# A change to a kernel

A Trainium2 kernel in Tile for eight cores. Each change is traced through the code before it is run; then its result is given, and at the end why.

## The inputs

From the reference program:

~~~python
kernel_name = 'mk_conv_attn_hybrid_d2_conv_nchw384_r4_2e5aeb'
~~~

The reference program's inputs, by name, type and shape, before any split over the cores:

~~~text
x: bfloat16 [32, 96, 32, 32]
L0_conv_qkv_w: bfloat16 [96, 288]
L0_conv_proj_w: bfloat16 [96, 96]
L0_conv_proj_b: bfloat16 [96]
L0_conv_ln_g: bfloat16 [96]
L0_conv_ln_b: bfloat16 [96]
L0_conv_fc1_w: bfloat16 [96, 384]
L0_conv_fc1_b: bfloat16 [384]
L0_conv_fc2_w: bfloat16 [384, 96]
L0_conv_fc2_b: bfloat16 [96]
L1_attn_Wk: bfloat16 [96, 96]
L1_attn_Wq: bfloat16 [96, 96]
L1_attn_Wv: bfloat16 [96, 96]
L1_attn_Wp: bfloat16 [96, 96]
L1_attn_bp: bfloat16 [96]
L1_ffn_W1: bfloat16 [384, 96]
L1_ffn_b1: bfloat16 [384]
L1_ffn_W2: bfloat16 [96, 384]
L1_ffn_b2: bfloat16 [96]
~~~

## The kernel

This version passes the check below.

~~~python
import math
import concourse.bass as bass
from concourse import mybir
from concourse.masks import make_identity
AF = mybir.ActivationFunctionType
ALU = mybir.AluOpType
AX = mybir.AxisListType
BF = mybir.dt.bfloat16
F32 = mybir.dt.float32
ET = mybir.EngineType
C = 96
L = 1024
NW = 4
G8 = [list(range(8))]
EXPSET = "natural_log_exp_and_others"
def input_shard_spec():
    return {}
def blocks(nc, t, bs, val, dtype_fill=0.0):
    n = t.shape[1] // bs
    nc.gpsimd.memset(t, val)
    v = t.rearrange("p (n b) -> p n b", b=bs)
    nc.gpsimd.affine_select(out=v, in_=v, pattern=[[-bs, n], [0, bs]], compare_op=ALU.is_ge, fill=0.0, base=0, channel_multiplier=1)
    nc.gpsimd.affine_select(out=v, in_=v, pattern=[[bs, n], [0, bs]], compare_op=ALU.is_ge, fill=0.0, base=bs - 1, channel_multiplier=-1)
def bins():
    return [
        [(0, 0, 512)],
        [(0, 512, 512)],
        [(1, 128, 512)],
        [(2, 256, 512)],
        [(1, 640, 384), (3, 384, 128)],
        [(2, 768, 256), (6, 768, 256)],
        [(3, 512, 512)],
        [(4, 512, 512)],
        [(5, 640, 384), (7, 896, 128)],
    ]
def kernel(tc, ins, outs):
    nc = tc.nc
    out = outs[0]
    pid = nc.sync.partition_id()
    with (
        tc.sbuf_pool(name="cst", bufs=1) as cst,
        tc.sbuf_pool(name="wk", bufs=2) as wk,
        tc.sbuf_pool(name="w1", bufs=1) as w1,
        tc.sbuf_pool(name="sm", bufs=3) as sm,
        tc.sbuf_pool(name="pt", bufs=6) as ptp,
        tc.psum_pool(name="mp", bufs=3) as mp,
        tc.psum_pool(name="sp", bufs=2) as sp,
        tc.psum_pool(name="op", bufs=1) as opp,
        tc.manual_schedule(engines={ET.Activation, ET.PE, ET.DVE, ET.Pool}),
    ):
        K = Kern(tc, nc, ins, out, pid, cst, wk, w1, sm, ptp, mp, sp, opp)
        K.build()
class Kern:
    def __init__(self, tc, nc, ins, out, pid, cst, wk, w1, sm, ptp, mp, sp, opp):
        self.__dict__.update(locals())
        self.S = {}
    def mtile(self, shape, dt=F32):
        t = self.mp.tile([128, 512] if dt == F32 else [128, 1024], dt, name="mps", tag="m")
        return t
    def consts0(self):
        nc, cst, ins = self.nc, self.cst, self.ins
        self.x = []
        xv = ins["x"].rearrange("b c h w -> b c (h w)")
        for w in range(NW):
            t = cst.tile([C, L], BF, name=f"x{w}")
            self.x.append(t)
        nc.sync.dma_start(self.x[0][:], xv[bass.ds(self.pid, 1)].rearrange("b c f -> (b c) f"))
        def load(name, shape, src, eng=nc.sync):
            t = cst.tile(shape, BF, name=name)
            eng.dma_start(t[:], src)
            return t
        self.qkvw = load("qkvw", [C, 288], ins["L0_conv_qkv_w"][:, :])
        self.fc1w = load("fc1w", [C, 384], ins["L0_conv_fc1_w"][:, :], nc.gpsimd)
        self.fc2w = load("fc2w", [128, 3, C], ins["L0_conv_fc2_w"].rearrange("(k p) c -> p k c", p=128), nc.gpsimd)
        self.projw = load("projw", [C, C], ins["L0_conv_proj_w"][:, :], nc.gpsimd)
        vecs = cst.tile([C, 8], BF, name="vecs")
        for i, n in enumerate(["L0_conv_ln_g", "L0_conv_ln_b", "L0_conv_fc2_b", "L0_conv_proj_b", "L1_attn_bp", "L1_ffn_b2"]):
            nc.gpsimd.dma_start(vecs[:, i : i + 1], ins[n].rearrange("(c o) -> c o", o=1))
        self.fc1b = load("fc1b", [128, 3], ins["L0_conv_fc1_b"].rearrange("(k p) -> p k", p=128), nc.gpsimd)
        self.vecs = vecs
        for w in range(1, NW):
            nc.sync.dma_start(self.x[w][:], xv[bass.ds(self.pid + 8 * w, 1)].rearrange("b c f -> (b c) f"))
        wqkv = cst.tile([C, 3, C], BF, name="wqkv")
        for i, n in enumerate(["L1_attn_Wq", "L1_attn_Wk", "L1_attn_Wv"]):
            nc.sync.dma_start(wqkv[:, i, :], ins[n][:, :])
        self.wqkv = wqkv
        self.wp = load("wp", [C, C], ins["L1_attn_Wp"][:, :])
        self.w1r = load("w1r", [76, 5, C], ins["L1_ffn_W1"][0:380, :].rearrange("(g r) c -> r g c", g=5))
        self.w2r = load("w2r", [C, 384], ins["L1_ffn_W2"][:, :])
        self.w1c = cst.tile([97, 384], BF, name="w1c")
        nc.vector.memset(self.w1c[:], 0.0)
        nc.sync.dma_start(self.w1c[96:97, :], ins["L1_ffn_b1"].rearrange("(o n) -> o n", o=1))
        self.ident = cst.tile([128, 128], BF, name="ident")
        make_identity(nc, self.ident[:])
        self.gnm = cst.tile([C, C], F32, name="gnm")
        blocks(nc, self.gnm[:], 3, 1.0 / 3)
        self.hm = cst.tile([C, C], F32, name="hm")
        blocks(nc, self.hm[:], 12, 2.0 / math.pi)
        self.onec = cst.tile([128, 1], BF, name="onec")
        nc.vector.memset(self.onec[:], 1.0)
        self.cen = cst.tile([C, C], F32, name="cen")
        nc.gpsimd.memset(self.cen[:], -1.0 / C)
        nc.gpsimd.affine_select(out=self.cen[:], in_=self.cen[:], pattern=[[-1, C]], compare_op=ALU.not_equal, fill=1.0 - 1.0 / C, base=0, channel_multiplier=1)
    def consts1(self):
        nc, cst = self.nc, self.cst
        V = nc.vector
        vf = cst.tile([C, 8], F32, name="vf")
        V.tensor_copy(vf[:, 0:6], self.vecs[:, 0:6])
        self.vf = vf
        fc1g = cst.tile([C, 384], F32, name="fc1g")
        V.tensor_scalar(fc1g[:], self.fc1w[:], vf[:, 0:1], None, ALU.mult)
        p = self.mtile(None)
        nc.tensor.matmul(p[:C, 0:384], self.cen[:], fc1g[:], start=True, stop=True)
        self.fc1c = cst.tile([C, 384], BF, name="fc1c")
        V.tensor_copy(self.fc1c[:], p[:C, 0:384])
        p = self.mtile(None)
        for k in range(3):
            nc.tensor.matmul(p[:, k : k + 1], self.fc1w[:, 128 * k : 128 * k + 128], self.vecs[:, 1:2], start=True, stop=True, skip_group_check=True)
        nc.tensor.matmul(p[:C, 4:5], self.projw[:], self.vecs[:, 2:3], start=True, stop=True, skip_group_check=True)
        self.fb = cst.tile([128, 4], F32, name="fb")
        V.tensor_tensor(self.fb[:, 0:3], p[:, 0:3], self.fc1b[:], ALU.add)
        self.b0 = cst.tile([C, 1], F32, name="b0")
        V.tensor_tensor(self.b0[:], p[:C, 4:5], vf[:, 3:4], ALU.add)
        p = self.mtile(None, BF)
        nc.tensor.transpose(p[:C, 0:C], self.qkvw[:, 0:C], self.ident[:C, :C])
        self.wqT = cst.tile([C, C], BF, name="wqT")
        V.tensor_copy(self.wqT[:], p[:C, 0:C])
        p = self.mtile(None, BF)
        for k in range(3):
            nc.tensor.transpose(p[:C, 128 * k : 128 * k + 128], self.fc2w[:, k, :], self.ident[:])
        f2T = cst.tile([C, 384], BF, name="f2T")
        V.tensor_copy(f2T[:], p[:C, 0:384])
        p = self.mtile(None)
        for k in range(3):
            nc.tensor.matmul(p[:, C * k : C * k + C], f2T[:, 128 * k : 128 * k + 128], self.projw[:], start=True, stop=True, skip_group_check=True)
        self.w2p = cst.tile([128, 3, C], BF, name="w2p")
        V.tensor_copy(self.w2p[:].rearrange("p a b -> p (a b)"), p[:, 0:288])
    def consts2(self):
        nc, cst = self.nc, self.cst
        V = nc.vector
        wf = cst.tile([C, 288], F32, name="wf")
        V.tensor_copy(wf[:], self.wqkv[:].rearrange("p a b -> p (a b)"))
        p = self.mtile(None)
        nc.tensor.matmul(p[:C, 0:288], self.cen[:], wf[:], start=True, stop=True)
        self.wpad = cst.tile([C, 2, 2, 6, 32], BF, name="wpad")
        nc.gpsimd.memset(self.wpad[:].rearrange("p a b c d -> p (a b c d)"), 0.0)
        for a in range(2):
            for r in range(2):
                V.tensor_copy(self.wpad[:, a, r, :, 16 * r : 16 * r + 16], p[:C, 96 * a : 96 * a + 96].rearrange("p (j d) -> p j d", d=16))
        self.wv = cst.tile([C, C], BF, name="wv")
        V.tensor_copy(self.wv[:], p[:C, 192:288])
        pm = cst.tile([C, C], F32, name="pm")
        blocks(nc, pm[:], 16, 1.0)
        self.hsel = cst.tile([C, 6], F32, name="hsel")
        V.tensor_reduce(self.hsel[:], pm[:].rearrange("p (h d) -> p h d", d=16), AX.X, ALU.max)
        self.vp = []
        for i in range(2):
            t = cst.tile([128, 48, 17], BF, name=f"vp{i}")
            nc.gpsimd.memset(t[:].rearrange("p a b -> p (a b)"), 1.0)
            self.vp.append(t)
    def consts3(self):
        nc, cst = self.nc, self.cst
        V = nc.vector
        self.identf = cst.tile([128, 128], F32, name="identf")
        V.tensor_copy(self.identf[:], self.ident[:])
        rs = cst.tile([76, 5], F32, name="rs")
        V.tensor_reduce(rs[:], self.w1r[:], AX.X, ALU.add)
        o76 = cst.tile([76, 76], F32, name="o76")
        nc.gpsimd.memset(o76[:], -1.0 / (76 * 96))
        p = self.mtile(None)
        nc.tensor.matmul(p[:76, 0:5], o76[:], rs[:], start=True, stop=True)
        nm = cst.tile([76, 5], F32, name="nm")
        V.tensor_copy(nm[:], p[:76, 0:5])
        s1 = cst.tile([76, 5, C], BF, name="s1")
        for g in range(5):
            nc.scalar.activation(s1[:, g, :], self.w1r[:, g, :], AF.Sign, bias=nm[:, g : g + 1])
        cm = cst.tile([76, 5], F32, name="cm")
        V.tensor_reduce(cm[:], s1[:], AX.X, ALU.add)
        V.tensor_scalar(cm[:], cm[:], 1.0 / C, None, ALU.mult)
        s1c = cst.tile([76, 5, C], BF, name="s1c")
        V.tensor_tensor(s1c[:], s1[:], cm[:].unsqueeze(2).broadcast_to([76, 5, C]), ALU.subtract)
        p = self.mtile(None, BF)
        for g in range(5):
            nc.tensor.transpose(p[:C, 76 * g : 76 * g + 76], s1c[:, g, :], self.ident[:76, :76])
        V.tensor_copy(self.w1c[0:C, 0:380], p[:C, 0:380])
        yield
        rs2 = cst.tile([C, 1], F32, name="rs2")
        V.tensor_reduce(rs2[:], self.w2r[:], AX.X, ALU.add)
        b19 = cst.tile([C, C], F32, name="b19")
        nc.gpsimd.memset(b19[:, 95:96], 0.0)
        blocks(nc, b19[:, 0:95], 19, -1.0 / (19 * 384))
        p = self.mtile(None)
        nc.tensor.matmul(p[:C, 0:1], b19[:], rs2[:], start=True, stop=True)
        nm2 = cst.tile([C, 1], F32, name="nm2")
        V.tensor_copy(nm2[:], p[:C, 0:1])
        s2 = cst.tile([C, 384], BF, name="s2")
        nc.scalar.activation(s2[:], self.w2r[:], AF.Sign, bias=nm2[:])
        self.w2t = cst.tile([128, 3, C], BF, name="w2t")
        p = self.mtile(None, BF)
        for k in range(3):
            nc.tensor.transpose(p[:, C * k : C * k + C], s2[:, 128 * k : 128 * k + 128], self.ident[:C, :C])
        V.tensor_copy(self.w2t[:].rearrange("p a b -> p (a b)"), p[:, 0:288])
        nc.vector.memset(self.w2t[:, :, 95:96], 0.0)
        yield
        self.ones_f = cst.tile([1, 128], F32, name="ones_f")
        V.memset(self.ones_f[:], 1.0)
        self.tn2 = []
        for w in range(NW):
            t = cst.tile([97, L], BF, name=f"tn2_{w}")
            nc.gpsimd.memset(t[96:97, :], 1.0)
            self.tn2.append(t)
        gm = cst.tile([32, 32], F32, name="gm")
        nc.gpsimd.memset(gm[:, 30:32], 0.0)
        blocks(nc, gm[:, 0:30], 6, 1.0)
        gd = nc.dram_tensor("gmask_d", [32, 32], F32)
        nc.sync.dma_start(gd[:, :], gm[:])
        self.gmask = cst.tile([128, 4, 32], F32, name="gmask")
        gv = gd[:, :].rearrange("(w c) n -> c w n", c=8)
        nc.sync.dma_start(self.gmask[:], gv[bass.ds(self.pid, 1)].broadcast_to([128, 4, 32]))
        self.valid = cst.tile([128, 4], F32, name="valid")
        V.tensor_reduce(self.valid[:], self.gmask[:], AX.X, ALU.max)
        self.G = []
        for i in range(2):
            t = cst.tile([1, 32], F32, name=f"G{i}")
            V.memset(t[:], 0.0)
            self.G.append(t)
        yield
    def lnstats(self, src, eps, dst, mode):
        nc, sm, wk = self.nc, self.sm, self.wk
        V = nc.vector
        sq = wk.tile([C, L], BF, name="lnsq", tag="lnsq")
        eng = V if mode == 0 else nc.gpsimd
        for n in range(2):
            sl = slice(512 * n, 512 * n + 512)
            eng.tensor_tensor(sq[:, sl], src[:, sl], src[:, sl], ALU.mult)
        yield
        if mode:
            yield
        p = self.mtile(None)
        for i in range(8):
            nc.tensor.matmul(p[:, i : i + 1], src[:, 128 * i : 128 * i + 128], self.onec[:C, :], start=True, stop=True, skip_group_check=True)
        for i in range(8):
            nc.tensor.matmul(p[:, 8 + i : 9 + i], sq[:, 128 * i : 128 * i + 128], self.onec[:C, :], start=True, stop=True, skip_group_check=True)
        m = sm.tile([128, 16], F32, name="lnm", tag="lnm")
        V.tensor_scalar(m[:], p[:, 0:16], 1.0 / C, None, ALU.mult)
        var = sm.tile([128, 8], F32, name="lnv", tag="lnv")
        V.tensor_tensor(var[:], m[:, 0:8], m[:, 0:8], ALU.mult)
        V.tensor_tensor(var[:], m[:, 8:16], var[:], ALU.subtract)
        V.tensor_scalar(var[:], var[:], 0.0, eps, ALU.max, ALU.add)
        yield
        lv = sm.tile([128, 8], F32, name="lnl", tag="lnl")
        nc.scalar.activation(lv[:], var[:], AF.Ln)
        r = sm.tile([128, 8], BF, name="lnr", tag="lnr")
        nc.scalar.activation(r[:], lv[:], AF.Exp, scale=-0.5)
        if mode:
            self.nd = getattr(self, "nd", 0) + 1
            rd = nc.dram_tensor(f"rstd{self.nd}", [1, L], BF)
            nc.sync.dma_start(rd[:, :].rearrange("o (i p) -> p (o i)", p=128), r[:])
            bc = wk.tile([C, L], BF, name="lnbc", tag="lnbc")
            nc.sync.dma_start(bc[:], rd[:, :].broadcast_to([C, L]))
            for _ in range(4):
                yield
            V.tensor_tensor(dst[0:C, :], src[:], bc[:], ALU.mult)
            yield
            return
        yield
        for n in range(2):
            p = self.mtile(None)
            for i in range(4):
                j = 4 * n + i
                nc.tensor.matmul(p[:C, 128 * i : 128 * i + 128], r[:, j : j + 1].broadcast_to([128, C]), self.ident[:], start=True, stop=True, skip_group_check=True)
            V.tensor_tensor(dst[0:C, 512 * n : 512 * n + 512], src[:, 512 * n : 512 * n + 512], p[:C, :], ALU.mult)
            yield
    def gn(self, w):
        nc, sm = self.nc, self.sm
        V = nc.vector
        x = self.x[w]
        st = sm.tile([C, 2, 6], F32, name="gst", tag="gst")
        for n in range(2):
            V.bn_stats(st[:, n, :], x[:, 512 * n : 512 * n + 512])
        mv = sm.tile([C, 2], F32, name="gmv", tag="gmv")
        V.bn_aggr(mv[:], st[:].rearrange("p a b -> p (a b)"))
        V.scalar_tensor_tensor(mv[:, 1:2], mv[:, 0:1], mv[:, 0:1], mv[:, 1:2], ALU.mult, ALU.add)
        yield
        p = self.mtile(None)
        nc.tensor.matmul(p[:C, 0:2], self.gnm[:], mv[:], start=True, stop=True)
        g = sm.tile([C, 2], F32, name="gg", tag="gg")
        V.tensor_copy(g[:], p[:C, 0:2])
        nv = sm.tile([C, 1], F32, name="gnv", tag="gnv")
        V.scalar_tensor_tensor(nv[:], g[:, 0:1], g[:, 0:1], g[:, 1:2], ALU.mult, ALU.subtract)
        V.tensor_scalar(nv[:], nv[:], -1.0, 0.0, ALU.mult, ALU.max)
        V.tensor_scalar(nv[:], nv[:], 1e-5, None, ALU.add)
        yield
        lv = sm.tile([C, 1], F32, name="glv", tag="glv")
        nc.scalar.activation(lv[:], nv[:], AF.Ln)
        r = sm.tile([C, 1], F32, name="gr", tag="gr")
        nc.scalar.activation(r[:], lv[:], AF.Exp, scale=-0.5)
        xs = self.wk.tile([C, L], BF, name="xs", tag="xs")
        V.tensor_scalar(xs[:], x[:], g[:, 0:1], r[:], ALU.subtract, ALU.mult)
        self.S["xs", w] = xs
        yield
    def l0a(self, w):
        nc, sm, wk = self.nc, self.sm, self.wk
        V, P = nc.vector, nc.gpsimd
        xs = self.S["xs", w]
        qkv = self.w1.tile([128, 8, 288], BF, name="qkv", tag="qkv")
        for i in range(8):
            p = self.mtile(None)
            nc.tensor.matmul(p[:, 0:288], xs[:, 128 * i : 128 * i + 128], self.qkvw[:], start=True, stop=True)
            V.tensor_copy(qkv[:, i, :], p[:, 0:288])
            if i % 2:
                yield
        sq = self.w1.tile([128, 8, 192], BF, name="sqk", tag="sqk")
        for h in range(2):
            P.tensor_tensor(sq[:, 4 * h : 4 * h + 4, :], qkv[:, 4 * h : 4 * h + 4, 0:192], qkv[:, 4 * h : 4 * h + 4, 0:192], ALU.mult)
        yield
        n2 = sm.tile([128, 8, 16], F32, name="n2", tag="n2")
        for h in range(2):
            V.tensor_reduce(n2[:, 4 * h : 4 * h + 4, :], sq[:, 4 * h : 4 * h + 4, :].rearrange("p t (h d) -> p (t h) d", d=12), AX.X, ALU.add)
        yield
        ln = sm.tile([128, 8, 16], F32, name="nln", tag="nln")
        nc.scalar.activation(ln[:], n2[:], AF.Ln)
        qn = sm.tile([128, 8, 8], F32, name="qn", tag="qn")
        rk = sm.tile([128, 8, 8], F32, name="rk", tag="rk")
        nc.scalar.activation(rk[:], ln[:, :, 8:16], AF.Exp, scale=-0.5)
        nc.scalar.activation(qn[:], ln[:, :, 0:8], AF.Exp, scale=0.5)
        yield
        kn = self.w1.tile([128, 8, C], BF, name="kn", tag="kn")
        vq = self.w1.tile([128, 8, C], BF, name="vq", tag="vq")
        def bc(t):
            return t[:].unsqueeze(3).broadcast_to([128, 8, 8, 12])
        for t, src, r in ((kn, qkv[:, :, 96:192], rk), (vq, qkv[:, :, 192:288], qn)):
            for i in range(0, 8, 4):
                P.tensor_tensor(
                    t[:, i : i + 4, :].rearrange("p t (h d) -> p (t h) d", d=12),
                    src[:, i : i + 4, :].rearrange("p t (h d) -> p t h d", d=12),
                    r[:, i : i + 4, :].unsqueeze(3).broadcast_to([128, 4, 8, 12]),
                    ALU.mult,
                )
        yield
        p = self.mtile(None)
        for i in range(8):
            nc.tensor.matmul(p[:C, 0:C], kn[:, i, :], qkv[:, i, 192:288], start=(i == 0), stop=(i == 7))
        abd = sm.tile([C, C], BF, name="abd", tag="abd")
        V.tensor_tensor(abd[:], p[:C, 0:C], self.hm[:], ALU.mult)
        p = self.mtile(None)
        nc.tensor.matmul(p[:C, 0:C], self.wqT[:], abd[:], start=True, stop=True)
        M = sm.tile([C, C], BF, name="Mq", tag="Mq")
        V.tensor_copy(M[:], p[:C, 0:C])
        yield
        o = self.w1.tile([128, 8, C], BF, name="o0", tag="o0")
        osq = self.w1.tile([128, 8, C], BF, name="osq", tag="osq")
        on2 = sm.tile([128, 8, 8], F32, name="on2", tag="on2")
        for n in range(2):
            p = self.mtile(None)
            for i in range(4):
                j = 4 * n + i
                nc.tensor.matmul(p[:, C * i : C * i + C], xs[:, 128 * j : 128 * j + 128], M[:], start=True, stop=True, skip_group_check=True)
            sl = slice(4 * n, 4 * n + 4)
            V.tensor_tensor(o[:, sl, :], p[:, 0:384].rearrange("p (a b) -> p a b", b=C), vq[:, sl, :], ALU.add)
            P.tensor_tensor(osq[:, sl, :], o[:, sl, :], o[:, sl, :], ALU.mult)
            V.tensor_reduce(on2[:, sl, :], osq[:, sl, :].rearrange("p t (h d) -> p (t h) d", d=12), AX.X, ALU.add)
            yield
        ln2 = sm.tile([128, 8, 8], F32, name="oln", tag="oln")
        nc.scalar.activation(ln2[:], on2[:], AF.Ln)
        ro = sm.tile([128, 8, 8], F32, name="ro", tag="ro")
        nc.scalar.activation(ro[:], ln2[:], AF.Exp, scale=-0.5)
        oh = self.w1.tile([128, 8, C], BF, name="oh", tag="oh")
        yield
        for i in range(0, 8, 4):
            P.tensor_tensor(
                oh[:, i : i + 4, :].rearrange("p t (h d) -> p (t h) d", d=12),
                o[:, i : i + 4, :].rearrange("p t (h d) -> p t h d", d=12),
                ro[:, i : i + 4, :].unsqueeze(3).broadcast_to([128, 4, 8, 12]),
                ALU.mult,
            )
        yield
        p = self.mtile(None, BF)
        for i in range(8):
            nc.tensor.transpose(p[:C, 128 * i : 128 * i + 128], oh[:, i, :], self.ident[:])
        oT = wk.tile([C, L], BF, name="oT", tag="oT")
        V.tensor_copy(oT[:], p[:C, :])
        self.S["oT", w] = oT
        yield
    def silu(self, w):
        nc = self.nc
        hs = self.wk.tile([128, 3, L], BF, name="hs", tag="hs")
        xr = self.S["xr", w]
        for k in range(3):
            for n in range(2):
                sl = slice(512 * n, 512 * n + 512)
                p = self.mtile(None)
                nc.tensor.matmul(p[:], self.fc1c[:, 128 * k : 128 * k + 128], xr[:, sl], start=True, stop=True)
                nc.scalar.activation(hs[:, k, sl], p[:], AF.Silu, bias=self.fb[:, k : k + 1])
        self.S["hs", w] = hs
    def expset(self):
        self.nc.scalar.preload_act_table_set(EXPSET)
    def l0b(self, w):
        nc = self.nc
        V = nc.vector
        hs, oT = self.S["hs", w], self.S["oT", w]
        x1 = self.cst.tile([C, L], BF, name=f"x1_{w}")
        for n in range(2):
            sl = slice(512 * n, 512 * n + 512)
            p = self.mtile(None)
            nc.tensor.matmul(p[:C, :], self.projw[:], oT[:, sl], start=True, stop=False)
            for k in range(3):
                nc.tensor.matmul(p[:C, :], self.w2p[:, k, :], hs[:, k, sl], start=False, stop=(k == 2))
            V.scalar_tensor_tensor(x1[:, sl], p[:C, :], self.b0[:], self.x[w][:, sl], ALU.add, ALU.add)
            yield
        self.S["x1", w] = x1
    def pre(self, w):
        nc, wk = self.nc, self.wk
        V, P = nc.vector, nc.gpsimd
        x1 = self.S["x1", w]
        tn = wk.tile([C, L], BF, name="tn", tag="tn")
        yield from self.lnstats(x1, 1e-5, tn, 0 if w == 0 else 1)
        vt = wk.tile([128, 8, C], BF, name="vt", tag="vt")
        for n in range(2):
            p = self.mtile(None)
            for i in range(4):
                j = 4 * n + i
                nc.tensor.matmul(p[:, C * i : C * i + C], tn[:, 128 * j : 128 * j + 128], self.wv[:], start=True, stop=True, skip_group_check=True)
            V.tensor_copy(vt[:, 4 * n : 4 * n + 4, :], p[:, 0:384].rearrange("p (a b) -> p a b", b=C))
            yield
        vd = nc.dram_tensor(f"vd{w}", [6144, 16], BF)
        nc.sync.dma_start(vd[:, :].rearrange("(i p j) d -> p i (j d)", p=128, j=6), vt[:])
        vp = self.vp[w % 2]
        nc.sync.dma_start(vp[:, :, 0:16], vd[:, :].rearrange("(b p) d -> p b d", p=128))
        yield
        res = []
        for a in range(2):
            dst = wk.tile([C, L], BF, name="qk%d" % a, tag="qk%d" % a)
            for n in range(2):
                p = self.mtile(None)
                first = [True] * 3
                for j in range(6):
                    for r in range(2):
                        for g in range(3):
                            h = 2 * g + r
                            lo, hi = 1024 * h + 512 * n, 1024 * h + 512 * n + 512
                            t0 = -((j - lo) // 6)
                            t1 = -((j - hi) // 6)
                            p0 = 6 * t0 + j - lo
                            cnt = t1 - t0
                            nc.tensor.matmul(
                                p[32 * g : 32 * g + 32, p0 : p0 + 6 * (cnt - 1) + 1 : 6],
                                self.wpad[:, a, r, j, :],
                                tn[:, t0:t1],
                                start=first[g],
                                stop=(j == 5 and r == 1),
                                skip_group_check=True,
                            )
                            first[g] = False
                V.tensor_copy(dst[:, 512 * n : 512 * n + 512], p[:C, :])
                yield
            res.append(dst)
        yield
        km = wk.tile([C, 6, L], BF, name="km", tag="km")
        for h in range(6):
            V.tensor_scalar(km[:, h, :], res[1][:], self.hsel[:, h : h + 1], None, ALU.mult)
            if h % 2:
                yield
        self.S["q", w], self.S["k", w], self.S["vp", w] = res[0], km, vp
        yield
    def bin_list(self):
        rows = bins()
        return [(w, pair, bi, row) for w in range(NW) for pair in ((0, 1), (2, 3), (4, 5)) for bi, row in enumerate(rows)]
    def qk(self, job):
        nc = self.nc
        w, pair, bi, row = job
        q, ks = self.S["q", w], self.S["k", w]
        s = self.sp.tile([128, 2, 512], F32, name="S", tag="S")
        for hh, h in enumerate(pair):
            off = 0
            for kb, t0, wd in row:
                nc.tensor.matmul(
                    s[:, hh, off : off + wd],
                    ks[:, h, 128 * kb : 128 * kb + 128],
                    q[:, t0 : t0 + wd],
                    start=True,
                    stop=True,
                    skip_group_check=True,
                )
                off += wd
        return s
    def ex(self, job, s):
        nc = self.nc
        w, pair, bi, row = job
        pt = self.ptp.tile([128, 2, 512], BF, name="pt", tag="pt")
        nc.scalar.activation(pt[:], s[:], AF.Exp, scale=C**-0.5)
        off = 0
        for kb, t0, wd in row:
            if t0 == 128 * kb:
                d = pt[:, :, off : off + 128]
                nc.gpsimd.affine_select(out=d, in_=d, pattern=[[0, 2], [1, 128]], compare_op=ALU.is_ge, fill=0.0, base=0, channel_multiplier=-1)
            off += wd
        return pt
    def pv(self, job, pt):
        nc = self.nc
        V = nc.vector
        w, pair, bi, row = job
        vp = self.S["vp", w]
        first = bi == 0
        if first:
            self.ot = self.opp.tile([128, 512], F32, name="ot", tag="ot")
            if pair[0] == 0:
                self.S["op", w] = self.wk.tile([128, 48, 16], BF, name="opos", tag="opos")
        ot, op = self.ot, self.S["op", w]
        lst = []
        off = 0
        for kb, t0, wd in row:
            for c in range(wd // 128):
                lst.append((t0 // 128 + c == kb, kb, t0 // 128 + c, off + 128 * c))
            off += wd
        lst.sort()
        for dg, kb, qb, o in lst:
            for hh, h in enumerate(pair):
                s = 8 * hh + qb
                nc.tensor.matmul(
                    ot[:, 17 * s : 17 * s + 17],
                    pt[:, hh, o : o + 128],
                    vp[:, 8 * h + kb, :],
                    start=first,
                    stop=True,
                    skip_group_check=True,
                )
                first = False
        if bi == 8:
            ov = ot[:, 0:272].rearrange("p (a b) -> p a b", b=17)
            rc = self.sm.tile([128, 16], F32, name="rc", tag="rc")
            V.reciprocal(rc[:], ov[:, :, 16])
            h = pair[0]
            V.tensor_tensor(op[:, 8 * h : 8 * h + 16, :], ov[:, :, 0:16], rc[:].unsqueeze(2).broadcast_to([128, 16, 16]), ALU.mult)
    def post(self, w):
        nc, wk = self.nc, self.wk
        V = nc.vector
        for _ in range(3 if w < 3 else 0):
            yield
        od = nc.dram_tensor(f"od{w}", [6144, 16], BF)
        nc.sync.dma_start(od[:, :].rearrange("(b p) d -> p b d", p=128), self.S["op", w][:])
        ot = wk.tile([128, 8, C], BF, name="otok", tag="otok")
        nc.sync.dma_start(ot[:], od[:, :].rearrange("(i p j) d -> p i (j d)", p=128, j=6))
        for _ in range(4):
            yield
        p = self.mtile(None, BF)
        for i in range(8):
            nc.tensor.transpose(p[:C, 128 * i : 128 * i + 128], ot[:, i, :], self.ident[:])
        oT = wk.tile([C, L], BF, name="oT1", tag="oT")
        V.tensor_copy(oT[:], p[:C, :])
        yield
        t2 = self.cst.tile([C, L], BF, name=f"t2_{w}")
        for n in range(2):
            sl = slice(512 * n, 512 * n + 512)
            p = self.mtile(None)
            nc.tensor.matmul(p[:C, :], self.wp[:], oT[:, sl], start=True, stop=True)
            V.scalar_tensor_tensor(t2[:, sl], p[:C, :], self.vf[:, 4:5], self.S["x1", w][:, sl], ALU.add, ALU.add)
            yield
        self.S["t2", w] = t2
    def exch(self, mx, parts, which, w):
        nc, sm, tc = self.nc, self.sm, self.tc
        V = nc.vector
        p = self.mtile(None)
        nc.tensor.transpose(p[0:1, 0:parts], mx[0:parts, 0:1], self.identf[0:parts, 0:parts])
        m = self.cst.tile([1, 1], F32, name=f"xm{which}{w}")
        V.tensor_reduce(m[:], p[0:1, 0:parts], AX.X, ALU.max)
        g = self.cst.tile([1, 8], F32, name=f"xg{which}{w}")
        with tc.collective(replica_groups=G8, shared_outs=[g[:]], sems=1) as cc:
            (recv,) = cc.sems
            inc = cc.remote_dma_broadcast_einops(g[:], m[:], remote_sem=recv, repeat="R p f -> S p (R f)")
            cc.wait_inc(recv, inc, acquire=[g[:]])
        self.S["g", which, w] = g
    def gamma(self, which, w):
        nc, sm = self.nc, self.sm
        V = nc.vector
        lo, hi = {0: (0, 1), 1: (0, 2), 2: (1, 2), 3: (3, 3)}[w]
        G = self.G[which]
        for v in range(lo, hi + 1):
            if ("cp", which, v) not in self.S:
                V.tensor_copy(G[:, 8 * v : 8 * v + 8], self.S["g", which, v][:])
                self.S["cp", which, v] = 1
        n = 8 * (hi - lo + 1)
        p = self.mtile(None)
        nc.tensor.matmul(p[:, 0:n], self.ones_f[:], G[:, 8 * lo : 8 * hi + 8], start=True, stop=True)
        t = sm.tile([128, 32], F32, name="gt", tag="gt")
        V.tensor_tensor(t[:, 0:n], p[:, 0:n], self.gmask[:, w, 8 * lo : 8 * hi + 8], ALU.mult)
        g = sm.tile([128, 4], F32, name="gk", tag="gk")
        V.tensor_reduce(g[:, 0:1], t[:, 0:n], AX.X, ALU.max)
        V.tensor_scalar(g[:, 1:2], g[:, 0:1], 1e-5, None, ALU.add)
        V.tensor_scalar(g[:, 0:1], g[:, 0:1], 1e-30, None, ALU.max)
        V.reciprocal(g[:, 2:4], g[:, 0:2])
        V.tensor_scalar(g[:, 2:3], g[:, 2:3], 128.0 - 1e-5, None, ALU.mult)
        V.tensor_scalar(g[:, 3:4], g[:, 3:4], 128.0, None, ALU.mult)
        k = self.cst.tile([128, 1], F32, name=f"k{which}{w}")
        V.tensor_tensor(k[:], g[:, 2:3], g[:, 3:4], ALU.min)
        V.tensor_tensor(k[:], k[:], self.valid[:, w : w + 1], ALU.mult)
        return k
    def ffa(self, w):
        nc, sm = self.nc, self.sm
        V, P = nc.vector, nc.gpsimd
        t2 = self.S["t2", w]
        tn2 = self.tn2[w]
        yield from self.lnstats(t2, 1e-5, tn2, 0 if w == 3 else 1)
        mx = sm.tile([128, 8], F32, name="mx", tag="mx")
        for k in range(3):
            for n in range(2):
                p = self.mtile(None)
                nc.tensor.matmul(p[:], self.w1c[:, 128 * k : 128 * k + 128], tn2[:, 512 * n : 512 * n + 512], start=True, stop=True)
                V.tensor_reduce(mx[:, 2 * k + n : 2 * k + n + 1], p[:], AX.X, ALU.max, apply_absolute_value=True)
            yield
        V.tensor_reduce(mx[:, 6:7], mx[:, 0:6], AX.X, ALU.max)
        self.exch(mx[:, 6:7], 128, 0, w)
        yield
    def ffg(self, w):
        nc = self.nc
        k1 = self.gamma(0, w)
        h = self.wk.tile([128, 3, L], BF, name="hf", tag="hs")
        for k in range(3):
            for n in range(2):
                sl = slice(512 * n, 512 * n + 512)
                p = self.mtile(None)
                nc.tensor.matmul(p[:], self.w1c[:, 128 * k : 128 * k + 128], self.tn2[w][:, sl], start=True, stop=True)
                nc.scalar.activation(h[:, k, sl], p[:], AF.Gelu, scale=k1[:])
        self.S["h", w] = h
    def ffb(self, w):
        nc, sm = self.nc, self.sm
        V = nc.vector
        h = self.S["h", w]
        y = self.cst.tile([C, L], F32, name=f"y{w}")
        mx = sm.tile([128, 8], F32, name="mx2", tag="mx")
        for n in range(2):
            sl = slice(512 * n, 512 * n + 512)
            p = self.mtile(None)
            for k in range(3):
                nc.tensor.matmul(p[:C, :], self.w2t[:, k, :], h[:, k, sl], start=(k == 0), stop=(k == 2))
            nc.scalar.activation(y[:, sl], p[:C, :], AF.Identity, bias=self.vf[:, 5:6])
            V.tensor_reduce(mx[:C, n : n + 1], y[:, sl], AX.X, ALU.max, apply_absolute_value=True)
            yield
        V.tensor_reduce(mx[:C, 2:3], mx[:C, 0:2], AX.X, ALU.max)
        self.exch(mx[:, 2:3], C, 1, w)
        self.S["y", w] = y
        yield
    def ffc(self, w):
        nc, tc = self.nc, self.tc
        V = nc.vector
        k2 = self.gamma(1, w)
        yield
        fin = self.wk.tile([C, L], BF, name="fin", tag="fin")
        V.scalar_tensor_tensor(fin[:], self.S["y", w][:], k2[:C, :], self.S["t2", w][:], ALU.mult, ALU.add)
        yield
        every = self.w1.tile([C, 8, L], BF, name="every", tag="every")
        with tc.collective(replica_groups=G8, shared_outs=[every[:]], sems=1) as cc:
            (recv,) = cc.sems
            inc = cc.remote_dma_broadcast_einops(every[:], fin[:], remote_sem=recv, repeat="R p f -> S p R f")
            cc.wait_inc(recv, inc, acquire=[every[:]])
        nc.sync.dma_start(self.out[8 * w : 8 * w + 8].rearrange("b c h w -> c b (h w)"), every[:])
        yield
    def one(self, f, *a):
        f(*a)
        yield
    def seq(self, *gens):
        for g in gens:
            yield from g
    def rr(self, *gens):
        gens = [g for g in gens]
        while gens:
            for g in list(gens):
                try:
                    yield next(g)
                except StopIteration:
                    gens.remove(g)
    def run(self, g):
        for _ in g:
            pass
    def l0(self, w, *cluster):
        def mlp():
            xr = self.wk.tile([C, L], BF, name="xr", tag="xr")
            self.S["xr", w] = xr
            yield from self.lnstats(self.S["xs", w], 1e-5, xr, 0 if w == 0 else 1)
        return self.seq(
            self.gn(w),
            self.rr(self.l0a(w), mlp()),
            self.one(self.cluster, w, *cluster),
            self.l0b(w),
            self.one(self.consts2) if w == 0 else iter(()),
            self.pre(w),
        )
    def cluster(self, w, *ffg):
        for f in ffg:
            self.ffg(f)
        if w is not None:
            self.silu(w)
        self.expset()
    def build(self):
        one, seq, rr = self.one, self.seq, self.rr
        self.expset()
        self.consts0()
        self.consts1()
        self.run(self.l0(0))
        jobs = self.bin_list()
        sides = {
            0: (lambda: rr(self.consts3(), self.l0(1)), 51),
            1: (lambda: rr(seq(self.post(0), self.ffa(0)), self.l0(2)), 67),
            2: (lambda: rr(seq(self.post(1), self.ffa(1)), seq(self.l0(3, 0), self.ffb(0))), 70),
            3: (lambda: seq(self.post(2), self.ffa(2), one(self.cluster, None, 1, 2), rr(seq(self.ffb(1), self.ffc(0)), seq(self.ffb(2), self.ffc(1)))), 40),
        }
        s_next = self.qk(jobs[0])
        prev = None
        side, rate, acc = None, 0, 0.0
        self.cnt = 0
        def step(amount):
            nonlocal acc, side
            acc += amount
            while acc >= 1:
                acc -= 1
                if side is not None:
                    try:
                        next(side)
                        self.cnt += 1
                    except StopIteration:
                        side = None
        for i, job in enumerate(jobs):
            w = job[0]
            if i % 27 == 0:
                mk, n = sides[w]
                side, rate, acc = mk(), n / 25.0, 0.0
                self.cnt = 0
            s = s_next
            if i % 27 == 26 and side is not None:
                for _ in side:
                    self.cnt += 1
                print("LEFT wave", w, self.cnt)
                side = None
            if i + 1 < len(jobs):
                s_next = self.qk(jobs[i + 1])
            step(rate / 2)
            pt = self.ex(job, s)
            step(rate / 2)
            if prev is not None:
                self.pv(*prev)
            prev = (job, pt)
        self.pv(*prev)
        self.run(seq(self.post(3), self.ffa(3), self.ffc(2), one(self.ffg, 3), self.ffb(3), self.ffc(3)))
~~~

## The check

Each version is built for the chip and then run in the instruction-level simulator with its race detector on. The run must end, and the outputs must be finite and agree with the reference within bounds. A version can fail by a data race, a semaphore race, a deadlock, NaN or inf, wrong values, a read of memory that it has not written, or a refusal by the build. The simulator fills memory that was never written with NaN and refuses most reads of bytes that still belong to an earlier tile. Tile gives a tile its slot at its first write; tiles of one tag take their slots in the order in which the code first writes them, while other ready work may be reordered; a deadlock over slots is found when the kernel is built. The race detector takes semaphore waits and drains, with what follows from them, as order. Queue order serves between TensorE's matmuls and transposes, except in the row-tile case below; on another engine it does not order a compute instruction's write after an earlier compute instruction's read, whatever the distance. It also counts as data races, when nothing orders them, two engines on one PSUM bank and 32-partition quadrant, reads included; two matmuls from different row tiles of one tiling mode into one bank and quadrant; and two Pool instructions in which different Q7 cores both read or both write the same 16 partitions, the cores being counted from each operand's start partition. A wait on an engine's compute instruction covers its earlier compute instructions. Most reads of SBUF or PSUM bytes last written under another tensor's name are refused, padding included.

## Change 1, to the kernel above

~~~diff
--- before.py
+++ after.py
@@ -43,20 +43,36 @@
         tc.sbuf_pool(name="w1", bufs=1) as w1,
         tc.sbuf_pool(name="sm", bufs=3) as sm,
         tc.sbuf_pool(name="pt", bufs=6) as ptp,
-        tc.psum_pool(name="mp", bufs=3) as mp,
+        tc.psum_pool(name="mp", bufs=2) as mp,
+        tc.psum_pool(name="mq", bufs=1) as mq,
         tc.psum_pool(name="sp", bufs=2) as sp,
         tc.psum_pool(name="op", bufs=1) as opp,
-        tc.manual_schedule(engines={ET.Activation, ET.PE, ET.DVE, ET.Pool}),
     ):
-        K = Kern(tc, nc, ins, out, pid, cst, wk, w1, sm, ptp, mp, sp, opp)
+        K = Kern(tc, nc, ins, out, pid, cst, wk, w1, sm, ptp, mp, mq, sp, opp)
         K.build()
 class Kern:
-    def __init__(self, tc, nc, ins, out, pid, cst, wk, w1, sm, ptp, mp, sp, opp):
+    def __init__(self, tc, nc, ins, out, pid, cst, wk, w1, sm, ptp, mp, mq, sp, opp):
         self.__dict__.update(locals())
         self.S = {}
-    def mtile(self, shape, dt=F32):
-        t = self.mp.tile([128, 512] if dt == F32 else [128, 1024], dt, name="mps", tag="m")
-        return t
+        self.fence = None
+        self.since = []
+    def mtile(self, shape, dt=F32, b=False):
+        pool = self.mq if b else self.mp
+        return pool.tile([128, 512] if dt == F32 else [128, 1024], dt, name="mps", tag="m")
+    def after(self, inst, *befores):
+        for b in befores:
+            self.tc.add_manual_dep(inst.ins, b.ins.name, mybir.DependencyInfo(mybir.DependencyClass.NoSync, mybir.DependencyReason.DATA), reason="act table")
+    def act(self, *a, **kw):
+        i = self.nc.scalar.activation(*a, **kw)
+        if self.fence is not None:
+            self.after(i, self.fence)
+        self.since.append(i)
+        return i
+    def actc(self, *a, **kw):
+        i = self.nc.scalar.activation(*a, **kw)
+        self.after(i, *self.since)
+        self.since = [i]
+        return i
     def consts0(self):
         nc, cst, ins = self.nc, self.cst, self.ins
         self.x = []
@@ -153,7 +169,14 @@
         blocks(nc, pm[:], 16, 1.0)
         self.hsel = cst.tile([C, 6], F32, name="hsel")
         V.tensor_reduce(self.hsel[:], pm[:].rearrange("p (h d) -> p h d", d=16), AX.X, ALU.max)
-        self.vp = []
+        self.vp, self.qz, self.kz = [], [], []
+        for i in range(2):
+            q = cst.tile([128, L], BF, name=f"qz{i}")
+            nc.gpsimd.memset(q[96:128, :], 0.0)
+            k = cst.tile([128, 6, L], BF, name=f"kz{i}")
+            nc.gpsimd.memset(k[96:128, :, :].rearrange("p a b -> p (a b)"), 0.0)
+            self.qz.append(q)
+            self.kz.append(k)
         for i in range(2):
             t = cst.tile([128, 48, 17], BF, name=f"vp{i}")
             nc.gpsimd.memset(t[:].rearrange("p a b -> p (a b)"), 1.0)
@@ -173,7 +196,7 @@
         V.tensor_copy(nm[:], p[:76, 0:5])
         s1 = cst.tile([76, 5, C], BF, name="s1")
         for g in range(5):
-            nc.scalar.activation(s1[:, g, :], self.w1r[:, g, :], AF.Sign, bias=nm[:, g : g + 1])
+            self.act(s1[:, g, :], self.w1r[:, g, :], AF.Sign, bias=nm[:, g : g + 1])
         cm = cst.tile([76, 5], F32, name="cm")
         V.tensor_reduce(cm[:], s1[:], AX.X, ALU.add)
         V.tensor_scalar(cm[:], cm[:], 1.0 / C, None, ALU.mult)
@@ -194,7 +217,7 @@
         nm2 = cst.tile([C, 1], F32, name="nm2")
         V.tensor_copy(nm2[:], p[:C, 0:1])
         s2 = cst.tile([C, 384], BF, name="s2")
-        nc.scalar.activation(s2[:], self.w2r[:], AF.Sign, bias=nm2[:])
+        self.act(s2[:], self.w2r[:], AF.Sign, bias=nm2[:])
         self.w2t = cst.tile([128, 3, C], BF, name="w2t")
         p = self.mtile(None, BF)
         for k in range(3):
@@ -225,7 +248,7 @@
             V.memset(t[:], 0.0)
             self.G.append(t)
         yield
-    def lnstats(self, src, eps, dst, mode):
+    def lnstats(self, src, eps, dst, mode, b=False):
         nc, sm, wk = self.nc, self.sm, self.wk
         V = nc.vector
         sq = wk.tile([C, L], BF, name="lnsq", tag="lnsq")
@@ -236,7 +259,7 @@
         yield
         if mode:
             yield
-        p = self.mtile(None)
+        p = self.mtile(None, b=b)
         for i in range(8):
             nc.tensor.matmul(p[:, i : i + 1], src[:, 128 * i : 128 * i + 128], self.onec[:C, :], start=True, stop=True, skip_group_check=True)
         for i in range(8):
@@ -249,9 +272,9 @@
         V.tensor_scalar(var[:], var[:], 0.0, eps, ALU.max, ALU.add)
         yield
         lv = sm.tile([128, 8], F32, name="lnl", tag="lnl")
-        nc.scalar.activation(lv[:], var[:], AF.Ln)
+        self.act(lv[:], var[:], AF.Ln)
         r = sm.tile([128, 8], BF, name="lnr", tag="lnr")
-        nc.scalar.activation(r[:], lv[:], AF.Exp, scale=-0.5)
+        self.act(r[:], lv[:], AF.Exp, scale=-0.5)
         if mode:
             self.nd = getattr(self, "nd", 0) + 1
             rd = nc.dram_tensor(f"rstd{self.nd}", [1, L], BF)
@@ -265,7 +288,7 @@
             return
         yield
         for n in range(2):
-            p = self.mtile(None)
+            p = self.mtile(None, b=b)
             for i in range(4):
                 j = 4 * n + i
                 nc.tensor.matmul(p[:C, 128 * i : 128 * i + 128], r[:, j : j + 1].broadcast_to([128, C]), self.ident[:], start=True, stop=True, skip_group_check=True)
@@ -292,9 +315,9 @@
         V.tensor_scalar(nv[:], nv[:], 1e-5, None, ALU.add)
         yield
         lv = sm.tile([C, 1], F32, name="glv", tag="glv")
-        nc.scalar.activation(lv[:], nv[:], AF.Ln)
+        self.act(lv[:], nv[:], AF.Ln)
         r = sm.tile([C, 1], F32, name="gr", tag="gr")
-        nc.scalar.activation(r[:], lv[:], AF.Exp, scale=-0.5)
+        self.act(r[:], lv[:], AF.Exp, scale=-0.5)
         xs = self.wk.tile([C, L], BF, name="xs", tag="xs")
         V.tensor_scalar(xs[:], x[:], g[:, 0:1], r[:], ALU.subtract, ALU.mult)
         self.S["xs", w] = xs
@@ -319,11 +342,11 @@
             V.tensor_reduce(n2[:, 4 * h : 4 * h + 4, :], sq[:, 4 * h : 4 * h + 4, :].rearrange("p t (h d) -> p (t h) d", d=12), AX.X, ALU.add)
         yield
         ln = sm.tile([128, 8, 16], F32, name="nln", tag="nln")
-        nc.scalar.activation(ln[:], n2[:], AF.Ln)
+        self.act(ln[:], n2[:], AF.Ln)
         qn = sm.tile([128, 8, 8], F32, name="qn", tag="qn")
         rk = sm.tile([128, 8, 8], F32, name="rk", tag="rk")
-        nc.scalar.activation(rk[:], ln[:, :, 8:16], AF.Exp, scale=-0.5)
-        nc.scalar.activation(qn[:], ln[:, :, 0:8], AF.Exp, scale=0.5)
+        self.act(rk[:], ln[:, :, 8:16], AF.Exp, scale=-0.5)
+        self.act(qn[:], ln[:, :, 0:8], AF.Exp, scale=0.5)
         yield
         kn = self.w1.tile([128, 8, C], BF, name="kn", tag="kn")
         vq = self.w1.tile([128, 8, C], BF, name="vq", tag="vq")
@@ -362,9 +385,9 @@
             V.tensor_reduce(on2[:, sl, :], osq[:, sl, :].rearrange("p t (h d) -> p (t h) d", d=12), AX.X, ALU.add)
             yield
         ln2 = sm.tile([128, 8, 8], F32, name="oln", tag="oln")
-        nc.scalar.activation(ln2[:], on2[:], AF.Ln)
+        self.act(ln2[:], on2[:], AF.Ln)
         ro = sm.tile([128, 8, 8], F32, name="ro", tag="ro")
-        nc.scalar.activation(ro[:], ln2[:], AF.Exp, scale=-0.5)
+        self.act(ro[:], ln2[:], AF.Exp, scale=-0.5)
         oh = self.w1.tile([128, 8, C], BF, name="oh", tag="oh")
         yield
         for i in range(0, 8, 4):
@@ -387,14 +410,16 @@
         hs = self.wk.tile([128, 3, L], BF, name="hs", tag="hs")
         xr = self.S["xr", w]
         for k in range(3):
+            p = self.sp.tile([128, 2, 512], F32, name="S", tag="S")
             for n in range(2):
-                sl = slice(512 * n, 512 * n + 512)
-                p = self.mtile(None)
-                nc.tensor.matmul(p[:], self.fc1c[:, 128 * k : 128 * k + 128], xr[:, sl], start=True, stop=True)
-                nc.scalar.activation(hs[:, k, sl], p[:], AF.Silu, bias=self.fb[:, k : k + 1])
+                nc.tensor.matmul(p[:, n, :], self.fc1c[:, 128 * k : 128 * k + 128], xr[:, 512 * n : 512 * n + 512], start=True, stop=True)
+            self.actc(hs[:, k, :], p[:].rearrange("p a b -> p (a b)"), AF.Silu, bias=self.fb[:, k : k + 1])
         self.S["hs", w] = hs
     def expset(self):
-        self.nc.scalar.preload_act_table_set(EXPSET)
+        i = self.nc.scalar.preload_act_table_set(EXPSET)
+        self.after(i, *self.since)
+        self.since = [i]
+        self.fence = i
     def l0b(self, w):
         nc = self.nc
         V = nc.vector
@@ -430,7 +455,7 @@
         yield
         res = []
         for a in range(2):
-            dst = wk.tile([C, L], BF, name="qk%d" % a, tag="qk%d" % a)
+            dst = wk.tile([C, L], BF, name="ktmp", tag="ktmp") if a else self.qz[w % 2]
             for n in range(2):
                 p = self.mtile(None)
                 first = [True] * 3
@@ -452,13 +477,13 @@
                                 skip_group_check=True,
                             )
                             first[g] = False
-                V.tensor_copy(dst[:, 512 * n : 512 * n + 512], p[:C, :])
+                V.tensor_copy(dst[:C, 512 * n : 512 * n + 512], p[:C, :])
                 yield
             res.append(dst)
         yield
-        km = wk.tile([C, 6, L], BF, name="km", tag="km")
+        km = self.kz[w % 2]
         for h in range(6):
-            V.tensor_scalar(km[:, h, :], res[1][:], self.hsel[:, h : h + 1], None, ALU.mult)
+            V.tensor_scalar(km[:C, h, :], res[1][:], self.hsel[:, h : h + 1], None, ALU.mult)
             if h % 2:
                 yield
         self.S["q", w], self.S["k", w], self.S["vp", w] = res[0], km, vp
@@ -488,7 +513,7 @@
         nc = self.nc
         w, pair, bi, row = job
         pt = self.ptp.tile([128, 2, 512], BF, name="pt", tag="pt")
-        nc.scalar.activation(pt[:], s[:], AF.Exp, scale=C**-0.5)
+        self.act(pt[:], s[:], AF.Exp, scale=C**-0.5)
         off = 0
         for kb, t0, wd in row:
             if t0 == 128 * kb:
@@ -543,7 +568,7 @@
         nc.sync.dma_start(ot[:], od[:, :].rearrange("(i p j) d -> p i (j d)", p=128, j=6))
         for _ in range(4):
             yield
-        p = self.mtile(None, BF)
+        p = self.mtile(None, BF, b=w < 3)
         for i in range(8):
             nc.tensor.transpose(p[:C, 128 * i : 128 * i + 128], ot[:, i, :], self.ident[:])
         oT = wk.tile([C, L], BF, name="oT1", tag="oT")
@@ -552,7 +577,7 @@
         t2 = self.cst.tile([C, L], BF, name=f"t2_{w}")
         for n in range(2):
             sl = slice(512 * n, 512 * n + 512)
-            p = self.mtile(None)
+            p = self.mtile(None, b=w < 3)
             nc.tensor.matmul(p[:C, :], self.wp[:], oT[:, sl], start=True, stop=True)
             V.scalar_tensor_tensor(t2[:, sl], p[:C, :], self.vf[:, 4:5], self.S["x1", w][:, sl], ALU.add, ALU.add)
             yield
@@ -560,7 +585,7 @@
     def exch(self, mx, parts, which, w):
         nc, sm, tc = self.nc, self.sm, self.tc
         V = nc.vector
-        p = self.mtile(None)
+        p = self.mtile(None, b=w < 3)
         nc.tensor.transpose(p[0:1, 0:parts], mx[0:parts, 0:1], self.identf[0:parts, 0:parts])
         m = self.cst.tile([1, 1], F32, name=f"xm{which}{w}")
         V.tensor_reduce(m[:], p[0:1, 0:parts], AX.X, ALU.max)
@@ -580,7 +605,7 @@
                 V.tensor_copy(G[:, 8 * v : 8 * v + 8], self.S["g", which, v][:])
                 self.S["cp", which, v] = 1
         n = 8 * (hi - lo + 1)
-        p = self.mtile(None)
+        p = self.mtile(None, b=w < 3)
         nc.tensor.matmul(p[:, 0:n], self.ones_f[:], G[:, 8 * lo : 8 * hi + 8], start=True, stop=True)
         t = sm.tile([128, 32], F32, name="gt", tag="gt")
         V.tensor_tensor(t[:, 0:n], p[:, 0:n], self.gmask[:, w, 8 * lo : 8 * hi + 8], ALU.mult)
@@ -600,11 +625,11 @@
         V, P = nc.vector, nc.gpsimd
         t2 = self.S["t2", w]
         tn2 = self.tn2[w]
-        yield from self.lnstats(t2, 1e-5, tn2, 0 if w == 3 else 1)
+        yield from self.lnstats(t2, 1e-5, tn2, 0 if w == 3 else 1, w < 3)
         mx = sm.tile([128, 8], F32, name="mx", tag="mx")
         for k in range(3):
             for n in range(2):
-                p = self.mtile(None)
+                p = self.mtile(None, b=w < 3)
                 nc.tensor.matmul(p[:], self.w1c[:, 128 * k : 128 * k + 128], tn2[:, 512 * n : 512 * n + 512], start=True, stop=True)
                 V.tensor_reduce(mx[:, 2 * k + n : 2 * k + n + 1], p[:], AX.X, ALU.max, apply_absolute_value=True)
             yield
@@ -616,11 +641,10 @@
         k1 = self.gamma(0, w)
         h = self.wk.tile([128, 3, L], BF, name="hf", tag="hs")
         for k in range(3):
+            p = self.sp.tile([128, 2, 512], F32, name="S", tag="S")
             for n in range(2):
-                sl = slice(512 * n, 512 * n + 512)
-                p = self.mtile(None)
-                nc.tensor.matmul(p[:], self.w1c[:, 128 * k : 128 * k + 128], self.tn2[w][:, sl], start=True, stop=True)
-                nc.scalar.activation(h[:, k, sl], p[:], AF.Gelu, scale=k1[:])
+                nc.tensor.matmul(p[:, n, :], self.w1c[:, 128 * k : 128 * k + 128], self.tn2[w][:, 512 * n : 512 * n + 512], start=True, stop=True)
+            self.actc(h[:, k, :], p[:].rearrange("p a b -> p (a b)"), AF.Gelu, scale=k1[:])
         self.S["h", w] = h
     def ffb(self, w):
         nc, sm = self.nc, self.sm
@@ -630,10 +654,10 @@
         mx = sm.tile([128, 8], F32, name="mx2", tag="mx")
         for n in range(2):
             sl = slice(512 * n, 512 * n + 512)
-            p = self.mtile(None)
+            p = self.mtile(None, b=w < 3)
             for k in range(3):
                 nc.tensor.matmul(p[:C, :], self.w2t[:, k, :], h[:, k, sl], start=(k == 0), stop=(k == 2))
-            nc.scalar.activation(y[:, sl], p[:C, :], AF.Identity, bias=self.vf[:, 5:6])
+            self.act(y[:, sl], p[:C, :], AF.Identity, bias=self.vf[:, 5:6])
             V.tensor_reduce(mx[:C, n : n + 1], y[:, sl], AX.X, ALU.max, apply_absolute_value=True)
             yield
         V.tensor_reduce(mx[:C, 2:3], mx[:C, 0:2], AX.X, ALU.max)
@@ -704,7 +728,6 @@
             2: (lambda: rr(seq(self.post(1), self.ffa(1)), seq(self.l0(3, 0), self.ffb(0))), 70),
             3: (lambda: seq(self.post(2), self.ffa(2), one(self.cluster, None, 1, 2), rr(seq(self.ffb(1), self.ffc(0)), seq(self.ffb(2), self.ffc(1)))), 40),
         }
-        s_next = self.qk(jobs[0])
         prev = None
         side, rate, acc = None, 0, 0.0
         self.cnt = 0
@@ -725,17 +748,13 @@
                 mk, n = sides[w]
                 side, rate, acc = mk(), n / 25.0, 0.0
                 self.cnt = 0
-            s = s_next
             if i % 27 == 26 and side is not None:
                 for _ in side:
                     self.cnt += 1
                 print("LEFT wave", w, self.cnt)
                 side = None
-            if i + 1 < len(jobs):
-                s_next = self.qk(jobs[i + 1])
-            step(rate / 2)
-            pt = self.ex(job, s)
-            step(rate / 2)
+            pt = self.ex(job, self.qk(job))
+            step(rate)
             if prev is not None:
                 self.pv(*prev)
             prev = (job, pt)
~~~

### Trace

1. The diff in order.
- Pools: `mp` goes from 3 to 2 bufs, and a new `mq` with 1 buf is added. `tc.manual_schedule(...)` is removed.
- `mtile` gains `b`, which selects `mq`. New `after`, `act` and `actc`, with state `fence` and `since`.
- `consts2`: new `qz0/1` [128,1024] and `kz0/1` [128,6,1024], with rows 96:128 set to zero.
- `activation` calls become `act`. `lnstats` gains `b`.
- `silu` and `ffg` use an `sp` tile, tag "S", with one 1024-wide `actc` per k.
- `expset` records a fence.
- `pre`: q goes into `qz[w % 2]`, k into `ktmp`, masked k into `kz[w % 2]`.
- `post`, `exch`, `gamma`, `ffa`, `ffb`: `b=w < 3`.
- Main loop: no `s_next`; `qk` then `ex`, one `step(rate)`, then `pv`.

2. PSUM space. `mp` takes 2 banks, `mq` 1, `sp` 2 tiles of 4096 bytes = 4 banks, `op` 1. The sum is 8 of 8, equal to 3+4+1 before. The BF `[128, 1024]` and F32 `[128, 512]` mtiles are both 2048 bytes, so they share tag "m" without growth.

3. SBUF space. Leaving: tag `qk0` (2 x 2048), `qk1` (2 x 2048), `km` (2 x 12288). Entering: `ktmp` (2 x 2048), `qz` (2 x 2048), `kz` (2 x 12288). The per-partition total is unchanged.

4. Can two mtile slots, or one in `mq`, deadlock? That needs a tile whose last reader comes in code order after the first write of a later tile that wants its slot. `lnstats`: p is filled by 16 matmuls and read by `V.tensor_scalar(m[:], p[:, 0:16]...` before the next yield. The broadcast loop: matmuls, `V.tensor_tensor(dst...`, then yield. `pre`: each qk tile ends with `V.tensor_copy(dst[:C, ...` before its yield. `ffa`: six tiles, each reduced before the next. `exch`: transpose, then reduce. `gamma`: matmul, then multiply. `consts1` finishes each p before rebinding it. No mtile crosses a yield, so one live tile is the most, and one slot suffices.

5. Tag "S". `pt = self.ex(job, self.qk(job))` reads s before `step`. A `cluster` run inside `step` allocates three tiles, each read by its `actc` before the next k. At most one is live against two slots, fewer than with `s_next`.

6. Can the manual edges make a cycle? `after(inst, *befores)` passes the later instruction as the source and the earlier name as the target. Every entry of `since` and `fence` was created earlier. First `expset`: `since` is empty, then `since=[preload]`. Wave 0: Ln and Exp are appended; the first Silu depends on all of them and sets `since=[Silu0]`; Silu1 depends on Silu0; the closing preload depends on Silu2. Wave 3: Gelu1, then Gelu2, then preload. All edges point back in code order, as do data edges and slot order. The earliest unscheduled instruction therefore always has its dependencies met, and no cycle forms.

7. Does freed scheduling put a function under the wrong table? Each `act` waits on the last preload, which waits on the cluster's `actc`s; each first `actc` waits on the acts before it. `ffg(3)` has no following `expset`, but the later Identity reads PSUM that depends on the Gelu output h. The Trainium skill's page "ScalarE: Activation LUTs" says a load is put before every activation that needs one, and that cheap filler functions are in every set. The fence limits switches.

8. Freed order and has_written. In `pv` only the first matmul into `ot` has `start=first`; most others use other 17-column ranges of the bank. If one of them ran ahead of the start, its bits would be cleared, though its data would stay. Every column range with several kb adds later, so that order matters. The start matmul is the tile's first write in code. For bi=0 that is `(False, 0, 1, 128)`, which does not wait on the diagonal `affine_select` for its own columns. Same-bank TensorE accesses within a tile keep queue order.

9. The `wpad` case: p has three starts, one per quadrant g, and `first[g]` falls at j=0, r=0. For n=0, g=1: h=2 has t0=341, in the first half of tn; r=1 has h=3, t0=512, in the second half, so it is ready no earlier than the start. g=0 lies in the first half; g=2 (683 and 853) in the second. n=1, g=1: 427 to 512, then 512 on. Readiness never favours a follower, and queue order agrees. The zero region is per bank and quadrant (the Trainium skill, "PSUM — Partial Sum Buffer"), so the three starts do not clear each other.

10. New 128-row operands. `qk` takes `ks[:, h, ...]` and `q[:, ...]`, now 128 rows. Rows 0:96 come from `dst[:C, ...]` and `km[:C, h, :]`; rows 96:128 from `nc.gpsimd.memset(q[96:128, :], 0.0)` and the kz memset, under the same tile names. `consts2` runs once, before `pre(0)` in `l0(0)`. Nothing later writes those rows, so waves 2 and 3 still read zeros, and the contraction adds exact zeros. Starts at partitions 0 and 96 are legal, and Pool touches only SBUF here. No other Pool instruction writes qz or kz.

11. Reuse of `qz[0]`: `pre(2)` runs in the wave 1 side, made at i=27, after `qk(jobs[26])`. Wave 0's reads precede the write in code, so the overwrite is a tracked write after read. At i=27 `S["q", 1]` exists, since the side is drained at i=26. At i=54 and i=81 likewise.

12. Does moving `step` bring `post` ahead of the last `pv`? i=27: rate 67/25=2.68, two nexts: one yield of `post(0)`, one of `l0(2)`; then `pv` of job 26 writes `op`. `post` reads on its fourth resumption. i=54: 2.8, the same. i=81: 1.6, one next. The last `pv` always comes first in code. Side resumptions keep their old order, so `hs`, `oT` and `mx` slots see the same sequence.

13. The wide activations: `hs[:, k, :]` and the flattened p are both [128,1024], fp32 across two banks, the footprint `ex` reads. Each matmul writes `p[:, n, :]`, one bank, start and stop. Bias `fb[:, k : k + 1]` and scale `k1[:]` stay [128,1].

14. Collectives. `exch` and `ffc` keep their `wait_inc(..., acquire=...)`, and all cores build the same stream. How the helper places its signals under free scheduling is not printed.

15. Weighing. No fault follows from the printed lines. The riskiest new access is the 128-row read in `qk`, closed by the two `[96:128]` memsets ahead of `pre(0)`; next is free PE order inside accumulation banks, closed by same-bank queue order. The remaining doubt is the unseen collective helper and the builder's treatment of the manual edges. The forecast is a pass.

Verdict before the run: it passes the check (chance of passing: 79 in 100).

### Result

The version passed the check.

## Why change 1 passed

A near version deadlocked:

~~~text
concourse.bass_interp.DeadlockException: Deadlock detected!
Tile S_1078 (needed by I-1079, InstMatmult from kernel.py::415) is waiting for a slot of tag 'S' (without tag= or offset=, a tile's tag is its name) of pool 'sp' (bufs=2); all of that tag's slots are held by S_1045, S_1074.
If the tiles on a line above must be live at the same time, raise bufs= for their tag or give some of them another tag.
Core 0, ins I-1080, InstMatmult from kernel.py::415 deadlocked waiting for instruction I-1079, InstMatmult from kernel.py::415 to start in instruction I-1080
[cut]
~~~

From that version to this one:

~~~diff
--- before.py
+++ after.py
@@ -729,5 +729,4 @@
             3: (lambda: seq(self.post(2), self.ffa(2), one(self.cluster, None, 1, 2), rr(seq(self.ffb(1), self.ffc(0)), seq(self.ffb(2), self.ffc(1)))), 40),
         }
-        s_next = self.qk(jobs[0])
         prev = None
         side, rate, acc = None, 0, 0.0
@@ -750,5 +749,4 @@
                 side, rate, acc = mk(), n / 25.0, 0.0
                 self.cnt = 0
-            s = s_next
             if i % 27 == 26 and side is not None:
                 for _ in side:
@@ -756,9 +754,6 @@
                 print("LEFT wave", w, self.cnt)
                 side = None
-            if i + 1 < len(jobs):
-                s_next = self.qk(jobs[i + 1])
-            step(rate / 2)
-            pt = self.ex(job, s)
-            step(rate / 2)
+            pt = self.ex(job, self.qk(job))
+            step(rate)
             if prev is not None:
                 self.pv(*prev)
~~~

The weak place is the two-slot tag "S". `silu` and `ffg` now take `self.sp.tile([128, 2, 512], F32, name="S", tag="S")`, the same tag as the attention scores. `cluster` runs inside `step`, so a score tile still unread there takes a slot away from it.

The line that keeps it right is `pt = self.ex(job, self.qk(job))`, followed by `step(rate)`. Each score tile has its reader issued before side work can run, so at most one tile is open in code order.

The near version issued `s_next = self.qk(jobs[i + 1])` and then `step(rate / 2)` before `pt = self.ex(job, s)`. Both slots were then taken, and S_1078, needed by a matmul at kernel.py::415, had none. The two holders, S_1045 and S_1074, are likely `s` and `s_next`; the message does not say which tiles they are.

Reordering could not free a slot. `ex` goes through `act`, which waits on `self.fence`; that preload waits on the cluster's `actc` instructions, and these wait for the slot. The slot limit is from the message, the cycle from the code.

The starting kernel kept the same lookahead safely, because its `silu` and `ffg` used `self.mtile(None)`, not `sp`.

The trace in hindsight. Step 5 decided it: one open "S" tile against two slots, "fewer than with `s_next`". Step 6 showed that the manual edges alone make no cycle. Step 5's "allocates three tiles" holds only for the clusters of waves 0 and 1: `cluster(3, 0)` and `cluster(None, 1, 2)` each allocate six, still one live at a time, so its conclusion stands.

Step 9 is false in three numbers, none of which changes its conclusion. "h=2 has t0=341": -((0-2048)//6) is 342. "683 and 853": the second is 854. "427 to 512, then 512 on": for n=1, h=3 starts at lo=3584, so t0=598.

The pass settles, for the check, the doubts left about the collective helper under free scheduling and the builder's handling of the manual edges; step 14 left the first open because those lines are not printed. Step 8's order inside the PSUM bank is also consistent with the pass. The chip: not run.

To carry over. When side work is moved onto a tag that a lookahead already uses, count the tiles of that tag whose reader is issued only after the side work, and follow any manual edge that makes those readers wait for it.
